# Re-dividing on-chip buffers in the Mamba block: the broadcast B rows move from four resident quarters to three slots, and the decay tile grows from two slots to three

A Trainium2 kernel in raw Bass, reviewed for correctness before it was run.

## The reference

~~~python
import numpy as np
import jax
import jax.numpy as jnp
def _softmax(x, axis=-1):
    return jax.nn.softmax(x, axis=axis)
def _gelu(x):
    return jax.nn.gelu(x, approximate=True)
def _silu(x):
    return jax.nn.silu(x)
def _sigmoid(x):
    return jax.nn.sigmoid(x)
def _layernorm(x, axis=-1, eps=1e-05):
    m = jnp.mean(x, axis=axis, keepdims=True)
    v = jnp.var(x, axis=axis, keepdims=True)
    return (x - m) / jnp.sqrt(v + eps)
def _scatter_add(tgt, idx, src, axis=0):
    return tgt.at[idx].add(src)
def _segment_sum(src, seg, n):
    return jax.ops.segment_sum(src, seg, n)
kernel_name = 'mk_seq_postln_d1_jaxref_r4_fc0ddc'
def setup_inputs(seed: int=0):
    np.random.seed(seed)
    _w = jnp.asarray
    def _L0_attn_setup():
        import jax, jax.numpy as jnp
        import numpy as np
        D_MODEL, D_STATE, D_CONV, D_INNER = (256, 16, 4, 512)
        BATCH, SEQ = (2, 512)
        key = jax.random.key(seed)
        ks = jax.random.split(key, 12)
        s = 0.02
        inp = {'x': jax.random.normal(ks[0], (BATCH, SEQ, D_MODEL), jnp.float32), 'W_in': jax.random.normal(ks[1], (D_MODEL, 2 * D_INNER), jnp.float32) * s, 'b_in': jnp.zeros((2 * D_INNER,), jnp.float32), 'conv_w': jax.random.normal(ks[2], (D_INNER, 1, D_CONV), jnp.float32) * s, 'conv_b': jnp.zeros((D_INNER,), jnp.float32), 'W_x': jax.random.normal(ks[3], (D_INNER, 2 * D_STATE), jnp.float32) * s, 'b_x': jnp.zeros((2 * D_STATE,), jnp.float32), 'W_dt': jax.random.normal(ks[4], (D_INNER, D_INNER), jnp.float32) * s, 'b_dt': jnp.zeros((D_INNER,), jnp.float32), 'A_log': jnp.log(jnp.tile(jnp.arange(1, D_STATE + 1, dtype=jnp.float32), (D_INNER, 1))), 'D': jnp.ones((D_INNER,), jnp.float32), 'W_out': jax.random.normal(ks[5], (D_INNER, D_MODEL), jnp.float32) * s, 'b_out': jnp.zeros((D_MODEL,), jnp.float32)}
        return inp
    _L0_attn_in = _L0_attn_setup()
    def _L0_ffn_setup():
        import jax, jax.numpy as jnp
        import numpy as np
        D_IN, D_HID = (256, 1024)
        def _ternary(key, shape):
            return jax.random.randint(key, shape, -1, 2).astype(jnp.float32)
        def _tlin(x, w, s):
            return jnp.einsum('bsi,oi->bso', x, w) * s
        key = jax.random.key(seed)
        ks = jax.random.split(key, 12)
        inv = lambda fan: 1.0 / np.sqrt(fan).astype(np.float32)
        return {'x': jax.random.normal(ks[0], (4, 512, D_IN), dtype=jnp.float32), 'w1_w': _ternary(ks[1], (D_HID, D_IN)), 'w1_s': jax.random.uniform(ks[2], (D_HID,), dtype=jnp.float32) * inv(D_IN), 'w2_w': _ternary(ks[3], (D_HID, D_IN)), 'w2_s': jax.random.uniform(ks[4], (D_HID,), dtype=jnp.float32) * inv(D_IN), 'h1_w': _ternary(ks[5], (D_HID, D_HID)), 'h1_s': jax.random.uniform(ks[6], (D_HID,), dtype=jnp.float32) * inv(D_HID), 'h2_w': _ternary(ks[7], (D_HID, D_HID)), 'h2_s': jax.random.uniform(ks[8], (D_HID,), dtype=jnp.float32) * inv(D_HID), 'w3_w': _ternary(ks[9], (D_IN, D_HID)), 'w3_s': jax.random.uniform(ks[10], (D_IN,), dtype=jnp.float32) * inv(D_HID)}
    _L0_ffn_in = _L0_ffn_setup()
    _d = {'L0_attn_x': _L0_attn_in['x'], 'L0_attn_W_in': _L0_attn_in['W_in'], 'L0_attn_b_in': _L0_attn_in['b_in'], 'L0_attn_conv_w': _L0_attn_in['conv_w'], 'L0_attn_conv_b': _L0_attn_in['conv_b'], 'L0_attn_W_x': _L0_attn_in['W_x'], 'L0_attn_b_x': _L0_attn_in['b_x'], 'L0_attn_W_dt': _L0_attn_in['W_dt'], 'L0_attn_b_dt': _L0_attn_in['b_dt'], 'L0_attn_A_log': _L0_attn_in['A_log'], 'L0_attn_D': _L0_attn_in['D'], 'L0_attn_W_out': _L0_attn_in['W_out'], 'L0_attn_b_out': _L0_attn_in['b_out'], 'L0_ffn_w1_w': _L0_ffn_in['w1_w'], 'L0_ffn_w1_s': _L0_ffn_in['w1_s'], 'L0_ffn_w2_w': _L0_ffn_in['w2_w'], 'L0_ffn_w2_s': _L0_ffn_in['w2_s'], 'L0_ffn_h1_w': _L0_ffn_in['h1_w'], 'L0_ffn_h1_s': _L0_ffn_in['h1_s'], 'L0_ffn_h2_w': _L0_ffn_in['h2_w'], 'L0_ffn_h2_s': _L0_ffn_in['h2_s'], 'L0_ffn_w3_w': _L0_ffn_in['w3_w'], 'L0_ffn_w3_s': _L0_ffn_in['w3_s']}
    _x0 = _d['L0_attn_x']
    _d['L0_attn_x'] = jax.random.normal(jax.random.fold_in(jax.random.key(seed), 1), (2, 4096, 256), dtype=_x0.dtype)
    del _x0
    return _d
def reference(L0_attn_x, L0_attn_W_in, L0_attn_b_in, L0_attn_conv_w, L0_attn_conv_b, L0_attn_W_x, L0_attn_b_x, L0_attn_W_dt, L0_attn_b_dt, L0_attn_A_log, L0_attn_D, L0_attn_W_out, L0_attn_b_out, L0_ffn_w1_w, L0_ffn_w1_s, L0_ffn_w2_w, L0_ffn_w2_s, L0_ffn_h1_w, L0_ffn_h1_s, L0_ffn_h2_w, L0_ffn_h2_s, L0_ffn_w3_w, L0_ffn_w3_s):
    def _L0_attn_ref(x, W_in, b_in, conv_w, conv_b, W_x, b_x, W_dt, b_dt, A_log, D, W_out, b_out):
        import jax, jax.numpy as jnp
        import numpy as np
        D_MODEL, D_STATE, D_CONV, D_INNER = (256, 16, 4, 512)
        BATCH, SEQ = (2, 512)
        d_inner, d_state = A_log.shape
        d_conv = conv_w.shape[-1]
        bsz, seq_len, _ = x.shape
        xz = x @ W_in + b_in
        xh, z = jnp.split(xz, 2, axis=-1)
        xc = jnp.transpose(xh, (0, 2, 1))
        xc = jax.lax.conv_general_dilated(xc, conv_w, window_strides=(1,), padding=[(d_conv - 1, 0)], dimension_numbers=('NCH', 'OIH', 'NCH'), feature_group_count=d_inner)
        xc = xc + conv_b[None, :, None]
        xh = jax.nn.silu(jnp.transpose(xc, (0, 2, 1)))
        A = -jnp.exp(A_log)
        x_dbl = xh @ W_x + b_x
        Bmat = x_dbl[..., d_state:]
        delta = jax.nn.softplus(xh @ W_dt + b_dt)
        def step(h, inp):
            d_t, b_t, u_t = inp
            dA = jnp.exp(d_t[:, :, None] * A)
            dBu = d_t[:, :, None] * b_t[:, None, :] * u_t[:, :, None]
            h = dA * h + dBu
            return (h, h.sum(-1))
        h0 = jnp.zeros((bsz, d_inner, d_state), x.dtype)
        _, ys = jax.lax.scan(step, h0, (jnp.swapaxes(delta, 0, 1), jnp.swapaxes(Bmat, 0, 1), jnp.swapaxes(xh, 0, 1)))
        y = jnp.swapaxes(ys, 0, 1) + xh * D
        y = y * jax.nn.silu(z)
        return y @ W_out + b_out
    def _L0_ffn_ref(x, w1_w, w1_s, w2_w, w2_s, h1_w, h1_s, h2_w, h2_s, w3_w, w3_s):
        import jax, jax.numpy as jnp
        import numpy as np
        D_IN, D_HID = (256, 1024)
        def _ternary(key, shape):
            return jax.random.randint(key, shape, -1, 2).astype(jnp.float32)
        def _tlin(x, w, s):
            return jnp.einsum('bsi,oi->bso', x, w) * s
        h = jax.nn.silu(_tlin(x, w1_w, w1_s)) * _tlin(x, w2_w, w2_s)
        h = jax.nn.gelu(_tlin(h, h1_w, h1_s), approximate=False)
        h = jax.nn.gelu(_tlin(h, h2_w, h2_s), approximate=False)
        return _tlin(h, w3_w, w3_s)
    x = L0_attn_x
    x = _layernorm(x + _L0_attn_ref(x, L0_attn_W_in, L0_attn_b_in, L0_attn_conv_w, L0_attn_conv_b, L0_attn_W_x, L0_attn_b_x, L0_attn_W_dt, L0_attn_b_dt, L0_attn_A_log, L0_attn_D, L0_attn_W_out, L0_attn_b_out), axis=-1)
    x = _layernorm(x + _L0_ffn_ref(x, L0_ffn_w1_w, L0_ffn_w1_s, L0_ffn_w2_w, L0_ffn_w2_s, L0_ffn_h1_w, L0_ffn_h1_s, L0_ffn_h2_w, L0_ffn_h2_s, L0_ffn_w3_w, L0_ffn_w3_s), axis=-1)
    return x
_drawn_inputs = setup_inputs
def setup_inputs(seed=0):
    import zlib
    import numpy as np
    out = dict(_drawn_inputs(seed))
    spreads = {'L0_attn_b_in': (0.0, 0.8),
     'L0_attn_conv_b': (0.0, 0.8),
     'L0_attn_b_x': (0.0, 0.8),
     'L0_attn_b_dt': (0.0, 0.8),
     'L0_attn_D': (1.0, 0.6),
     'L0_attn_b_out': (0.0, 0.8)}
    factors = {'L0_attn_W_in': 8.0,
     'L0_attn_conv_w': 8.0,
     'L0_attn_W_x': 8.0,
     'L0_attn_W_dt': 8.0,
     'L0_attn_A_log': 8.0,
     'L0_attn_W_out': 8.0,
     'L0_ffn_w1_w': 8.0,
     'L0_ffn_w1_s': 8.0,
     'L0_ffn_w2_w': 8.0,
     'L0_ffn_w2_s': 8.0,
     'L0_ffn_h1_w': 8.0,
     'L0_ffn_h1_s': 8.0,
     'L0_ffn_h2_w': 8.0,
     'L0_ffn_h2_s': 8.0,
     'L0_ffn_w3_w': 8.0,
     'L0_ffn_w3_s': 8.0}
    for name, (base, spread) in spreads.items():
        noise = np.random.default_rng([zlib.crc32(name.encode()), seed]).standard_normal(out[name].shape)
        drawn = base * np.exp(spread * noise) if base else spread * noise
        out[name] = jnp.asarray(drawn.astype(out[name].dtype))
    for name, factor in factors.items():
        out[name] = (out[name] * factor).astype(out[name].dtype)
    return out
~~~

## The kernel before

This version passed the check below.

Parts that the change does not touch are left out, as marked.

~~~python
from contextlib import ExitStack
import concourse.bass as bass
from concourse import mybir
F32 = mybir.dt.float32
F32R = mybir.dt.float32r
ALU = mybir.AluOpType
ACT = mybir.ActivationFunctionType
P = 128
T = 512
TB = T // P
LN_EPS = 1e-5
EXP_LN = "natural_log_exp_and_others"
def mamba_block(nc, w, x, x1, b_scratch):
    NBATCH, SEQ, DM = x.shape
    DI, NS = w["A_log"].shape
    NTAP = w["conv_w"].shape[2]
    G = DI // P
    KM = DM // P
    Q = 4
    NQ = NS // Q
    STEPS = NQ * G
    S = SEQ // T
    NPROJ = 2 * G
    NFRONT = KM + NPROJ + 1 + G
    FB = 3
    DVE_HALVES = (1, 2, 4, 5, 6, 8, 11, 13)
    H_SLOTS = 3
    H_SLOT = [i % H_SLOTS for i in range(STEPS - 1)] + [1]
    H_BEFORE = [max(j for j in range(-STEPS, i) if H_SLOT[j] == H_SLOT[i]) for i in range(STEPS)]
    PROJ_STEPS = (1, 2, 5, 6)
    TAP_STEP = 3
    CONV_STEP = 4
    SILU_STEP = 8
    B_STEP = 9
    DT_STEP = 11
    Y_GROUPS = 2
    OUT_STEPS = (3, 4)
    RES_STEPS = (4, 5)
    NORM_STEP = 7
    ROOT_STEP = 8
    SCALE_STEP = 9
    X_STEP = 10
    assert NBATCH == 2 and NFRONT % FB == 0 and STEPS == 16 and NPROJ == 2 * len(PROJ_STEPS)
    ctx = ExitStack()
    with ctx:
        def sb(name, shape, dt=F32):
            return ctx.enter_context(nc.sbuf_tensor(name, shape, dt))
        def sem(name):
            return ctx.enter_context(nc.semaphore(name))
        w_in = sb("w_in", [P, KM, 2 * DI])
        w_dt = sb("w_dt", [P, G, DI])
        w_b = sb("w_b", [P, G, NS])
        w_out = sb("w_out", [P, G, DM])
        b_in = sb("b_in", [P, NPROJ])
        conv_w = sb("conv_w", [P, G, NTAP])
        conv_b = sb("conv_b", [P, G])
        b_dt = sb("b_dt", [P, G])
        d_skip = sb("d_skip", [P, G])
        b_b = sb("b_b", [NS, 1])
        b_out = sb("b_out", [P, DM])
        a_log = sb("a_log", [P, G, NS])
        a_neg = sb("a_neg", [P, G, NS])
        ident = sb("ident", [P, P])
        x_tok = sb("x_tok", [P, 2, TB, DM])
        xT = sb("xT", [P, KM, T])
        xh_pad = sb("xh_pad", [P, G, NTAP - 1 + T])
        carry = sb("carry", [P, 2, G, NTAP - 1])
        u = sb("u", [P, 2, G, T])
        zs = sb("zs", [P, 2, G, T])
        dt_raw = sb("dt_raw", [P, T])
        dt_exp = sb("dt_exp", [P, T])
        dt_ln = sb("dt_ln", [P, T])
        dt_tmp = sb("dt_tmp", [P, T])
        delta = sb("delta", [P, 2, G, T])
        du = sb("du", [P, 2, G, T])
        b_rows = xT[0:NS, 0, :]
        b_all = sb("b_all", [P, NS, T])
        decay = sb("decay", [P, 2, Q, T])
        drive = sb("drive", [P, 2, Q, T])
        h = sb("h", [P, H_SLOTS, Q, T])
        state = sb("state", [P, 2, G, NS])
        r = sb("r", [P, TB, DM])
        stats = sb("stats", [P, TB, 6])
        mv = sb("mv", [P, TB, 2])
        rs = sb("rs", [P, 4, TB])
        ysum = [ctx.enter_context(nc.psum_tensor(f"ysum{g}", [P, T], F32)) for g in range(G)]
        front = [ctx.enter_context(nc.psum_tensor(f"front{i}", [P, T], F32)) for i in range(FB)]
        attn = ctx.enter_context(nc.psum_tensor("attn", [P, 2, DM], F32))
        weights_in = sem("weights_in")
        ident_zero = sem("ident_zero")
        ident_ready = sem("ident_ready")
        a_ready = sem("a_ready")
        a_exp = sem("a_exp")
        x_loaded = [sem(f"x_loaded{b}") for b in range(2)]
        front_full = sem("front_full")
        front_evac = sem("front_evac")
        first_tap = sem("first_tap")
        conv_done = sem("conv_done")
        carried = sem("carried")
        gates = sem("gates")
        act_chain = sem("act_chain")
        dve_chain = sem("dve_chain")
        delta_done = sem("delta_done")
        du_done = sem("du_done")
        b_stored = sem("b_stored")
        b_loaded = [sem(f"b_loaded{q}") for q in range(NQ)]
        decay_done = sem("decay_done")
        drive_done = sem("drive_done")
        scanned = sem("scanned")
        saved = sem("saved")
        h_summed = sem("h_summed")
# ... lines 112 to 114 left out
        attn_full = sem("attn_full")
        x_used = sem("x_used")
        residual = sem("residual")
        rs_ln = sem("rs_ln")
        var_ready = sem("var_ready")
        x1_ready = sem("x1_ready")
        x1_stored = sem("x1_stored")
        sp_passed = sem("sp_passed")
        dve_passed = sem("dve_passed")
        SOFT = 4
        block = ctx.enter_context(nc.Block())
        weight_loads = [
            (w_in[:], w["W_in"].rearrange("(k p) n -> p k n", p=P)),
            (w_dt[:], w["W_dt"].rearrange("(k p) n -> p k n", p=P)),
            (w_b[:], w["W_x"].rearrange("(k p) n -> p k n", p=P)[:, :, NS:2 * NS]),
            (w_out[:], w["W_out"].rearrange("(k p) n -> p k n", p=P)),
            (b_in[:], w["b_in"].rearrange("(k p) -> p k", p=P)),
# ... lines 132 to 134 left out
            (d_skip[:], w["D"].rearrange("(k p) -> p k", p=P)),
            (b_b[:], w["b_x"].rearrange("(n o) -> n o", o=1)[NS:2 * NS, :]),
            (b_out[:], w["b_out"].rearrange("(o n) -> o n", o=1).broadcast_to([P, DM])),
            (a_log[:], w["A_log"].rearrange("(k p) n -> p k n", p=P)),
        ]
        WEIGHTS = 16 * len(weight_loads)
        def for_tiles(eng, body):
            for b in range(2):
                body(0, b)
            with eng.Fori(1, S - 1) as s:
                for b in range(2):
                    body(s, b)
            for b in range(2):
                body(S - 1, b)
        def is_first(s, b):
            return isinstance(s, int) and s == 0 and b == 0
        def is_last(s, b):
            return isinstance(s, int) and s == S - 1 and b == 1
        def wait(eng, semaphore, value):
            if not (isinstance(value, int) and value <= 0):
                eng.wait_ge(semaphore, value)
        @block.sync
        def _(sp):
            for dst, src in weight_loads:
                sp.dma_start(dst, src, allow_slow_non_contiguous=True).then_inc(weights_in, 16)
            def load_x(s, b):
                sp.dma_start(x_tok[:, b], x[b, bass.ds(s * T, T), :].rearrange("(c p) d -> p c d", p=P)
                             ).then_inc(x_loaded[b], 16)
            def move_b(n, between=lambda: None):
                for q in range(NQ):
                    wait(sp, b_loaded[q], 16 * n)
                wait(sp, front_evac, NFRONT * n + KM + NPROJ + 1)
                sp.dma_start(b_scratch, b_rows).then_inc(b_stored, 16)
                wait(sp, b_stored, 16 * n + 16)
                sp.sem_inc(sp_passed, 1)
                for q in range(NQ):
                    if q == NQ - 1:
                        between()
                    wait(sp, drive_done, 2 * (STEPS * (n - 1) + (q + 1) * G))
                    sp.dma_start(b_all[:, q * Q:(q + 1) * Q, :],
                                 b_scratch[q * Q:(q + 1) * Q, :].rearrange("(o n) t -> o n t", o=1)
                                 .broadcast_to([P, Q, T])).then_inc(b_loaded[q], 16)
            def store_x1(s, b, n):
                wait(sp, x1_ready, TB * n + TB)
                sp.sem_inc(sp_passed, 1)
                sp.dma_start(x1[b, bass.ds(s * T, T), :].rearrange("(c p) d -> p c d", p=P), r[:]
                             ).then_inc(x1_stored, 16)
            load_x(0, 0)
            load_x(0, 1)
            move_b(0)
            def tile(s, b):
                n = 2 * s + b
                if not is_first(s, b):
                    store_x1(s if b == 1 else s - 1, 1 - b, n - 1)
                if is_last(s, b):
                    return
                def next_x():
                    if not (isinstance(s, int) and s == S - 1):
                        wait(sp, x_used, n + 1)
                        sp.sem_inc(sp_passed, 1)
                        load_x(s + 1, b)
                move_b(n + 1, next_x)
            for_tiles(sp, tile)
            store_x1(S - 1, 1, 2 * S - 1)
            sp.wait_ge(x1_stored, 16 * 2 * S)
        @block.gpsimd
        def _(pool):
            nc.gpsimd.memset(ident[:], 0.0).then_inc(ident_zero, 1)
            pool.wait_ge(ident_zero, 1)
            nc.gpsimd.affine_select(out=ident[:], in_=ident[:], compare_op=ALU.not_equal, fill=1.0,
                                    base=0, pattern=[[-1, P]], channel_multiplier=1).then_inc(ident_ready, 1)
            def tile(s, b):
                n = 2 * s + b
                for q in range(NQ):
                    pool.wait_ge(b_loaded[q], 16 * n + 16)
                    for g in range(G):
                        i = q * G + g
                        if q == 0:
                            pool.wait_ge(du_done, G * n + g + 1)
                        for k in range(0, Q, 2):
                            wait(pool, scanned, Q * (STEPS * n + i - 2) + k + 2)
                            nc.gpsimd.tensor_tensor(
                                drive[:, i % 2, k:k + 2], b_all[:, q * Q + k:q * Q + k + 2, :],
                                du[:, b, g:g + 1, :].broadcast_to([P, 2, T]), ALU.mult
                            ).then_inc(drive_done, 1)
            for_tiles(pool, tile)
        @block.scalar
        def _(act):
            act.wait_ge(weights_in, WEIGHTS)
            act.preload_act_table_set(EXP_LN)
            nc.scalar.activation(a_neg[:], a_log[:], ACT.Exp).then_inc(a_exp, 1)
            def evacuate(n, i, dst, bias=None):
                act.wait_ge(front_full, NFRONT * n + i + 1)
                rows = dst.shape[0]
                if bias is None:
                    nc.scalar.copy(dst, front[i % FB][:rows, :]).then_inc(front_evac, 1)
                else:
                    nc.scalar.activation(dst, front[i % FB][:rows, :], ACT.Identity, bias=bias
                                         ).then_inc(front_evac, 1)
            def front_part(n, b, i, half):
                if i == 0:
                    wait(act, b_stored, 16 * n)
                    evacuate(n, half, xT[:, half, :])
                elif i in PROJ_STEPS:
                    first = 2 * PROJ_STEPS.index(i)
                    if first == G:
                        wait(act, attn_full, 2 * (n - 1))
                    j = first + half
                    if j < G:
                        if j == 0:
# ... lines 245 to 248 left out
                elif i in (TAP_STEP, TAP_STEP + 1):
# ... lines 250 to 253 left out
                    nc.scalar.activation(u[:, b, g, :], xh_pad[:, g, 0:T], ACT.Identity,
                                         bias=conv_b[:, g:g + 1], scale=conv_w[:, g, 0:1]
                                         ).then_inc(first_tap, 1)
                elif i == SILU_STEP and half == 1:
                    act.wait_ge(front_evac, NFRONT * n + KM + NPROJ)
                    nc.scalar.activation(zs[:, b], zs[:, b], ACT.Silu).then_inc(gates, 1)
                    act.wait_ge(conv_done, G * n + G)
                    nc.scalar.activation(u[:, b], u[:, b], ACT.Silu).then_inc(gates, 1)
                    act.preload_act_table_set(EXP_LN)
                elif i == B_STEP and half == 1:
                    evacuate(n, KM + NPROJ, b_rows, b_b[:])
                elif DT_STEP <= i < DT_STEP + G and half == 1:
                    g = i - DT_STEP
                    wait(act, delta_done, G * n + g)
                    evacuate(n, KM + NPROJ + 1 + g, dt_raw[:], b_dt[:, g:g + 1])
                    act.wait_ge(front_evac, NFRONT * n + KM + NPROJ + 2 + g)
                    link = SOFT * (G * n + g)
                    nc.scalar.activation(dt_ln[:], dt_raw[:], ACT.Abs).then_inc(act_chain, 1)
                    act.wait_ge(act_chain, link + 1)
                    nc.scalar.activation(dt_exp[:], dt_ln[:], ACT.Exp, scale=-1.0).then_inc(act_chain, 1)
                    act.wait_ge(act_chain, link + 2)
                    nc.scalar.activation(dt_tmp[:], dt_exp[:], ACT.Identity, bias=1.0).then_inc(act_chain, 1)
                    nc.scalar.activation(dt_ln[:], dt_exp[:], ACT.Ln, bias=1.0).then_inc(act_chain, 1)
            for i in range(STEPS):
                for half in range(2):
                    front_part(0, 0, i, half)
            def tail_part(n, i):
                if i == ROOT_STEP:
                    act.wait_ge(var_ready, n + 1)
                    nc.scalar.activation(rs[:, 1], rs[:, 0], ACT.Ln).then_inc(rs_ln, 1)
                    act.wait_ge(rs_ln, 2 * n + 1)
                    nc.scalar.activation(rs[:, 2], rs[:, 1], ACT.Exp, scale=-0.5).then_inc(rs_ln, 1)
            def tile(s, b):
                n = 2 * s + b
                for q in range(NQ):
                    for g in range(G):
                        i = q * G + g
                        if q == 0:
                            act.wait_ge(delta_done, G * n + g + 1)
                        wait(act, scanned, Q * (STEPS * n + i - 1))
                        if is_first(s, b) and i == 0:
                            act.wait_ge(a_ready, 1)
                        for k in range(Q):
                            st = q * Q + k
                            nc.scalar.activation(decay[:, i % 2, k], delta[:, b, g, :], ACT.Exp,
                                                 scale=a_neg[:, g, st:st + 1]).then_inc(decay_done, 1)
                            if k % 2 == 1 and i >= 1 and not is_last(s, b):
                                front_part(n + 1, 1 - b, i - 1, k // 2)
                        if not is_first(s, b):
                            tail_part(n - 1, i)
                if not is_last(s, b):
                    for half in range(2):
                        front_part(n + 1, 1 - b, STEPS - 1, half)
            for_tiles(act, tile)
            tail_part(2 * S - 1, ROOT_STEP)
        @block.tensor
        def _(pe):
            def free_bank(n, i):
                wait(pe, front_evac, NFRONT * n + i - FB + 1)
            def front_part(n, b, i, s_next):
                if i == 0:
                    pe.wait_ge(x_loaded[b], 16 * s_next + 16)
                    for k in range(KM):
                        free_bank(n, k)
                        for c in range(TB):
                            mm = nc.tensor.transpose(front[k % FB][:, c * P:(c + 1) * P],
                                                     x_tok[:, b, c, k * P:(k + 1) * P], ident[:])
                        mm.then_inc(front_full, 1)
                elif i in PROJ_STEPS:
                    if i == 1:
                        pe.wait_ge(front_evac, NFRONT * n + KM)
                    first = 2 * PROJ_STEPS.index(i)
# ... lines 326 to 331 left out
                elif i == B_STEP:
# ... lines 333 to 335 left out
                    for k in range(G):
                        mm = nc.tensor.matmul(front[m % FB][:NS, :], w_b[:, k, :], u[:, b, k, :],
                                              start=(k == 0), stop=(k == G - 1))
                    mm.then_inc(front_full, 1)
# ... lines 340 to 359 left out
            pe.wait_ge(ident_ready, 1)
            for i in range(STEPS):
                front_part(0, 0, i, 0)
            def tile(s, b):
                n = 2 * s + b
                for q in range(NQ):
                    for g in range(G):
                        i = q * G + g
                        if not is_last(s, b):
                            front_part(n + 1, 1 - b, i, s + b)
                        if i in DVE_HALVES:
                            pe.wait_ge(halved, len(DVE_HALVES) * n + DVE_HALVES.index(i) + 1)
                            states = [h[:, H_SLOT[i], k, :] for k in range(Q // 2)]
                        else:
                            pe.wait_ge(scanned, Q * (STEPS * n + i + 1))
                            states = [h[:, H_SLOT[i], k, :] for k in range(Q)]
                        if q == 0:
                            wait(pe, y_evac, G * (n - 1) + g + 1)
                        for k, hk in enumerate(states):
                            mm = nc.tensor.matmul(ysum[g][:], ident[:], hk, start=(q == 0 and k == 0),
                                                  stop=(q == NQ - 1 and k == len(states) - 1))
                        mm.then_inc(h_summed, 1)
                        if not is_first(s, b):
                            tail_part(n - 1, 1 - b, i)
            for_tiles(pe, tile)
# ... lines 385 to 387 left out
        def _(dve):
# ... lines 389 to 391 left out
            nc.vector.memset(carry[:], 0.0).then_inc(carried, 1)
            nc.vector.tensor_scalar(a_neg[:], a_neg[:], -1.0, None, ALU.mult).then_inc(a_ready, 1)
            def front_part(n, b, i, chain):
                if i == 0:
# ... lines 396 to 411 left out
                if DT_STEP + 1 <= i < DT_STEP + 1 + G:
# ... lines 413 to 416 left out
                    nc.vector.scalar_tensor_tensor(dt_ln[:], dt_raw[:], 0.0, dt_ln[:],
                                                   ALU.max, ALU.add).then_inc(dve_chain, 1)
                    chain[0] += 2
                    dve.wait_ge(dve_chain, chain[0])
                    nc.vector.tensor_tensor(delta[:, b, g, :], dt_ln[:], dt_exp[:], ALU.subtract
                                            ).then_inc(delta_done, 1)
                    dve.wait_ge(delta_done, G * n + g + 1)
                    nc.vector.tensor_tensor(du[:, b, g, :], delta[:, b, g, :], u[:, b, g, :], ALU.mult
                                            ).then_inc(du_done, 1)
            def tail_part(n, b, i, chain):
                for g in range(Y_GROUPS * i, min(Y_GROUPS * (i + 1), G)):
                    dve.wait_ge(h_summed, STEPS * n + STEPS)
                    nc.vector.scalar_tensor_tensor(u[:, b, g, :], u[:, b, g, :], d_skip[:, g:g + 1], ysum[g][:],
                                                   ALU.mult, ALU.add).then_inc(y_evac, 1)
                    dve.wait_ge(y_evac, G * n + g + 1)
                    nc.vector.tensor_tensor(zs[:, b, g, :], u[:, b, g, :], zs[:, b, g, :], ALU.mult).then_inc(y_done, 1)
                if i in RES_STEPS:
                    half = RES_STEPS.index(i)
                    dve.wait_ge(attn_full, 2 * n + half + 1)
                    dve.wait_ge(x_used, n + 1)
                    part = r[:, 2 * half:2 * half + 2, :]
                    nc.vector.tensor_tensor(part, attn[:], part, ALU.add).then_inc(residual, 1)
                if i == NORM_STEP:
# ... lines 440 to 443 left out
                    dve.wait_ge(dve_chain, chain[0])
                    dve.sem_inc(dve_passed, 1)
                    for c in range(TB):
                        nc.vector.bn_aggr(mv[:, c], stats[:, c]).then_inc(dve_chain, 1)
                    chain[0] += TB
                    dve.wait_ge(dve_chain, chain[0])
                    nc.vector.tensor_scalar(rs[:, 0], mv[:, :, 1], LN_EPS, None, ALU.add).then_inc(var_ready, 1)
                if i == SCALE_STEP:
                    dve.wait_ge(rs_ln, 2 * n + 2)
# ... lines 453 to 461 left out
                    nc.vector.tensor_tensor(rs[:, 3], rs[:, 1], rs[:, 2], ALU.mult).then_inc(dve_chain, 1)
                    chain[0] += 1
                    dve.wait_ge(dve_chain, chain[0])
                    for c in range(TB):
                        nc.vector.tensor_scalar(r[:, c], r[:, c], mv[:, c, 0:1], rs[:, 3, c:c + 1],
                                                ALU.subtract, ALU.mult).then_inc(x1_ready, 1)
            FRONT_LINKS = G * (NTAP - 2) + 2 * G
            TAIL_LINKS = 2 * TB + 4
            chain = [0]
            for i in range(STEPS):
                front_part(0, 0, i, chain)
            assert chain[0] == FRONT_LINKS
            def tile(s, b):
                n = 2 * s + b
                start = FRONT_LINKS * (n + 1) + TAIL_LINKS * (0 if is_first(s, b) else (n - 1))
                chain = [start]
                for q in range(NQ):
                    for g in range(G):
                        i = q * G + g
                        wait(dve, h_summed, STEPS * n + H_BEFORE[i] + 1)
                        if q == 0 and g == 0:
                            dve.wait_ge(saved, 1 + STEPS * (n - 1) if not is_first(s, b) else 1)
                        for k in range(Q):
                            st = q * Q + k
                            if k % 2 == 0:
                                dve.wait_ge(drive_done, 2 * (STEPS * n + i) + k // 2 + 1)
                            dve.wait_ge(decay_done, Q * (STEPS * n + i) + k + 1)
                            nc.vector.tensor_tensor_scan(h[:, H_SLOT[i], k, :], decay[:, i % 2, k, :],
                                                         drive[:, i % 2, k, :], state[:, b, g, st:st + 1],
                                                         ALU.mult, ALU.add).then_inc(scanned, 1)
                        dve.wait_ge(scanned, Q * (STEPS * n + i + 1))
                        nc.vector.tensor_copy(state[:, b, g, q * Q:(q + 1) * Q], h[:, H_SLOT[i], :, T - 1]
                                              ).then_inc(saved, 1)
                        if i in DVE_HALVES:
                            dve.wait_ge(saved, STEPS * n + i + 2)
                            slot = H_SLOT[i]
                            nc.vector.tensor_tensor(h[:, slot, 0:Q // 2, :], h[:, slot, 0:Q // 2, :],
                                                    h[:, slot, Q // 2:Q, :], ALU.add).then_inc(halved, 1)
                        if not is_first(s, b):
                            tail_part(n - 1, 1 - b, i, chain)
                        if not is_last(s, b):
                            front_part(n + 1, 1 - b, i, chain)
                        if i == X_STEP:
                            wait(dve, x1_stored, 16 * n)
                            nc.vector.tensor_tensor(r[:], x_tok[:, b],
                                                    b_out[:].rearrange("p (o d) -> p o d", o=1)
                                                    .broadcast_to([P, TB, DM]), ALU.add).then_inc(x_used, 1)
            for_tiles(dve, tile)
            chain = [FRONT_LINKS * 2 * S + TAIL_LINKS * (2 * S - 1)]
            for i in range(STEPS):
                tail_part(2 * S - 1, 1, i, chain)
def ffn_block(nc, w, x1, out):
    NBATCH, SEQ, DM = x1.shape
    H = w["h1_w"].shape[0]
    KM = DM // P
    KH = H // P
    S = SEQ // T
    NT = NBATCH * S
    SET = 4
    STAGES = 6
    RAW = 4
    HALF = KH // 2
    OUT = HALF + 4
    NSETS = OUT + 1
    assert NSETS % 2 == 1 and HALF == SET and TB == 4 and KM == 2
    shapes = (("w1_w", KM, H), ("w2_w", KM, H), ("h1_w", KH, H), ("h2_w", KH, H), ("w3_w", KH, DM))
    pieces = [(name, o, kb) for name, kb, n_out in shapes for o in range(n_out // P)]
    TURNS = sum((kb + SET - 1) // SET for _, _, kb in pieces)
    ctx = ExitStack()
    with ctx:
        def sb(name, shape, dt=F32, stack=ctx):
            return stack.enter_context(nc.sbuf_tensor(name, shape, dt))
        def sem(name):
            return ctx.enter_context(nc.semaphore(name))
# ... lines 536 to 565 left out
        bank = [ctx.enter_context(nc.psum_tensor(f"bank{i}", [P, T], F32)) for i in range(2 * SET)]
# ... lines 567 to 574 left out
        class Sems:
            def __init__(self, tag):
# ... lines 577 to 599 left out
                self.y_stored = mode_sem("y_stored")
                self.sp_passed = mode_sem("sp_passed2")
                self.dve_passed = mode_sem("dve_passed2")
        sems_split, sems_whole = Sems("split"), Sems("whole")
        block = ctx.enter_context(nc.Block())
        def wait(eng, semaphore, value):
            if not (isinstance(value, int) and value <= 0):
                eng.wait_ge(semaphore, value)
        def for_tiles(eng, body):
# ... lines 609 to 615 left out
        def is_last(s, b):
            return isinstance(s, int) and s == S - 1 and b == 1
        def banks(i, b):
            h = (i + b) % 2
# ... lines 620 to 666 left out
        @block.sync
        def _(sp):
            for dst, src in ((s1, "w1_s"), (s2, "w2_s"), (s_h1, "h1_s"), (s_h2, "h2_s")):
                sp.dma_start(dst[:], w[src].rearrange("(k p) -> p k", p=P),
                             allow_slow_non_contiguous=True).then_inc(scales_in, 16)
            sp.dma_start(s3[:], w["w3_s"].rearrange("(o n) -> o n", o=1).broadcast_to([P, DM])
                         ).then_inc(scales_in, 16)
            sp_weights(split, sems_split)
            def program(m, q, parts):
                def load_x(s, b):
                    sp.dma_start(x_tok[:, b], x1[b, bass.ds(s * T, T), :].rearrange("(c p) d -> p c d", p=P)
                                 ).then_inc(q.x_loaded[b], 16)
                def tile(s, b):
                    n = 2 * s + b
                    sp.wait_ge(q.y_ready, TB * n + TB)
                    sp.sem_inc(q.sp_passed, 1)
                    sp.dma_start(out[b, bass.ds(s * T, T), :].rearrange("(c p) d -> p c d", p=P), r[:]
                                 ).then_inc(q.y_stored, 16)
                    if not (isinstance(s, int) and s == S - 1):
                        load_x(s + 1, b)
                load_x(0, 0)
                load_x(0, 1)
                for_tiles(sp, tile)
                sp.wait_ge(q.y_stored, 16 * NT)
            by_mode(sp, program)
        @block.gpsimd
        def _(pool):
# ... lines 694 to 698 left out
        def _(pe):
# ... lines 700 to 705 left out
            def program(m, q, parts):
                GATE_SETS = range(HALF)
                def free_set(n, i):
                    before, tile = (i - 2, n) if i >= 2 else (i - 2 + NSETS, n - 1)
                    if before in GATE_SETS:
                        wait(pe, q.dve_evac, (HALF + 1) * tile + before + 1)
                    elif before == OUT:
                        wait(pe, q.dve_evac, (HALF + 1) * tile + HALF + 1)
                    else:
                        wait(pe, q.act_evac, 4 * tile + before - HALF + 1)
                def product(dst, lhs, rhs, k, last_k):
                    for v in range(parts):
                        mm = nc.tensor.matmul(dst, lhs(v), rhs(v), start=(k == 0 and v == 0),
                                              stop=(k == last_k and v == parts - 1))
                    return mm
                def turn_x(b, s, target):
# ... lines 722 to 730 left out
                def tile(s, b):
                    n = 2 * s + b
                    pe.wait_ge(q.xT_ready, KM * n + KM)
                    for i in range(HALF):
                        free_set(n, i)
                        for j in range(SET):
                            name, o = ("w1_w", "w2_w")[j % 2], 2 * i + j // 2
                            for k in range(KM):
                                mm = product(banks(i, b)[j][:],
                                             lambda v: m[name][:, k, o * P:(o + 1) * P],
                                             lambda v: m["xT"][:, v, k, :], k, KM - 1)
                        mm.then_inc(q.set_full, 1)
                    for layer, (name, src) in enumerate((("h1_w", "a"), ("h2_w", "b"))):
                        for half in range(2):
                            i = HALF + 2 * layer + half
                            free_set(n, i)
                            for k in range(KH):
                                if half == 0:
                                    block_ready(n, layer, k)
                                for j in range(SET):
                                    o = half * SET + j
                                    mm = product(banks(i, b)[j][:],
                                                 lambda v: m[name][:, k, o * P:(o + 1) * P],
                                                 lambda v: m[src][:, v, k, :], k, KH - 1)
                            mm.then_inc(q.set_full, 1)
                    free_set(n, OUT)
                    if not is_last(s, b):
                        turn_x(1 - b, s + b, banks(OUT, b)[2:4])
                    for k in range(KH):
                        block_ready(n, 2, k)
                        for c in range(TB):
                            for v in range(parts):
                                mm = nc.tensor.matmul(
                                    banks(OUT, b)[c // 2][:, (c % 2) * DM:(c % 2 + 1) * DM],
                                    m["a"][:, v, k, c * P:(c + 1) * P], m["w3_w"][:, k, :],
                                    start=(k == 0 and v == 0 and c % 2 == 0),
                                    stop=(k == KH - 1 and v == parts - 1), skip_group_check=True)
                    mm.then_inc(q.set_full, 1)
                def block_ready(n, layer, k):
# ... lines 770 to 779 left out
        def _(act):
            act_weights(split, sems_split)
            act.wait_ge(scales_in, 16 * 5)
            def program(m, q, parts):
                def tile(s, b):
# ... lines 785 to 788 left out
                    for i in range(HALF):
                        act.wait_ge(q.set_full, NSETS * n + i + 1)
                        for j in range(2):
                            o = 2 * i + j
                            wait(act, q.gated, KH * n + o - 1)
                            nc.scalar.activation(gate[:, j], banks(i, b)[2 * j][:], ACT.Silu,
                                                 scale=s1[:, o:o + 1]).then_inc(q.gate_ready, 1)
                        if parts == 2 and i > 0:
                            for j in range(2):
                                gate_high(2 * i - 2 + j)
# ... lines 799 to 801 left out
                    for layer, (dst, scale) in enumerate((("b", s_h1), ("a", s_h2))):
                        for half in range(2):
# ... lines 804 to 819 left out
                            act.wait_ge(q.raw, 2 * KH * n + KH * layer + half * SET + SET)
                            act.sem_inc(q.act_evac, 1)
                    act.wait_ge(q.var_ready, n + 1)
                    nc.scalar.activation(rs[:, 1], rs[:, 0], ACT.Sqrt).then_inc(q.root, 1)
# ... lines 824 to 826 left out
        def _(dve):
# ... lines 828 to 838 left out
            dve.wait_ge(count_full, 1)
            nc.vector.tensor_scalar(flag[:], bank[0][0:1, 0:1], 0.0, None, ALU.not_equal).then_inc(flag_ready, 1)
            dve.wait_ge(scales_in, 16 * 5)
            def program(m, q, parts):
                LINKS = 2 * TB + 1
# ... lines 844 to 859 left out
                def tile(s, b):
# ... lines 861 to 864 left out
                    for i in range(HALF):
# ... lines 866 to 874 left out
                        dve.wait_ge(q.gated, KH * n + 2 * i + 2)
                        dve.sem_inc(q.dve_evac, 1)
                        if parts == 2 and i > 0:
                            for j in range(2):
                                gate_low(2 * i - 2 + j)
                    if parts == 2:
                        for o in range(KH - 2, KH):
                            gate_low(o)
                        for layer, dst in ((1, "b"), (2, "a")):
                            for o in range(KH):
                                if layer == 2 and o == SET and not is_last(s, b):
                                    x_parts(n + 1, banks(OUT, b)[2:4])
                                dve.wait_ge(q.raw, 2 * KH * n + KH * (layer - 1) + o + 1)
                                dve.wait_ge(q.high, 3 * KH * n + KH * layer + o + 1)
                                low(n, layer, o, m[dst])
                    elif not is_last(s, b):
                        x_parts(n + 1, banks(OUT, b)[2:4])
                    link = LINKS * n
# ... lines 893 to 912 left out
                    link = link + 2 * TB
                    nc.vector.tensor_scalar(rs[:, 0], mv[:, :, 1], LN_EPS, None, ALU.add).then_inc(q.var_ready, 1)
                    dve.wait_ge(q.root, n + 1)
                    nc.vector.reciprocal(rs[:, 2], rs[:, 1]).then_inc(q.chain, 1)
# ... lines 917 to 923 left out
def build(nc, ins, out):
    x = ins["L0_attn_x"]
    NBATCH, SEQ, DM = x.shape
    NS = ins["L0_attn_A_log"].shape[1]
    x1 = nc.dram_tensor("x1_scratch", (NBATCH, SEQ, DM), F32).ap()
    b_scratch = nc.dram_tensor("b_scratch", (NS, T), F32).ap()
    mamba_block(nc, {k[len("L0_attn_"):]: v for k, v in ins.items() if "attn" in k}, x, x1, b_scratch)
    ffn_block(nc, {k[len("L0_ffn_"):]: v for k, v in ins.items() if "ffn" in k}, x1, out)
_OUT = ((2, 4096, 256), "float32")
def kernel(**inputs):
# ... lines 934 to 939 left out
    for name in inputs:
        a = _np.ascontiguousarray(inputs[name])
        arrays[f"in_{name}"] = a
        ins[name] = nc.dram_tensor(f"in_{name}", a.shape, _mybir.dt.from_np(a.dtype), kind="ExternalInput").ap()
    out = nc.dram_tensor("out_0", _OUT[0], _mybir.dt.from_np(_np.dtype(_OUT[1])), kind="ExternalOutput").ap()
# ... lines 945 to 948 left out
~~~

## The change

The change keeps SBUF use constant while letting ScalarE run one more step ahead of the scans. `b_all` shrinks from sixteen rows to three slots of four, with quarters 1 and 3 sharing a slot through `B_SLOT = (0, 1, 2, 1)`. The freed space gives `decay` a third slot, indexed by the `H_SLOT` table that `h` already uses. The SP program is split into `store_b` and `load_b`, so that quarter 3 of a tile is fetched inside that tile, once quarter 1 has been consumed.

~~~diff
--- before.py
+++ after.py
@@ -23,8 +23,10 @@
     NPROJ = 2 * G
     NFRONT = KM + NPROJ + 1 + G
     FB = 3
     DVE_HALVES = (1, 2, 4, 5, 6, 8, 11, 13)
+    B_SLOTS = 3
+    B_SLOT = (0, 1, 2, 1)
     H_SLOTS = 3
     H_SLOT = [i % H_SLOTS for i in range(STEPS - 1)] + [1]
     H_BEFORE = [max(j for j in range(-STEPS, i) if H_SLOT[j] == H_SLOT[i]) for i in range(STEPS)]
     PROJ_STEPS = (1, 2, 5, 6)
@@ -73,10 +75,10 @@
         dt_tmp = sb("dt_tmp", [P, T])
         delta = sb("delta", [P, 2, G, T])
         du = sb("du", [P, 2, G, T])
         b_rows = xT[0:NS, 0, :]
-        b_all = sb("b_all", [P, NS, T])
-        decay = sb("decay", [P, 2, Q, T])
+        b_all = sb("b_all", [P, B_SLOTS * Q, T])
+        decay = sb("decay", [P, H_SLOTS, Q, T])
         drive = sb("drive", [P, 2, Q, T])
         h = sb("h", [P, H_SLOTS, Q, T])
         state = sb("state", [P, 2, G, NS])
         r = sb("r", [P, TB, DM])
@@ -159,42 +161,46 @@
                 sp.dma_start(dst, src, allow_slow_non_contiguous=True).then_inc(weights_in, 16)
             def load_x(s, b):
                 sp.dma_start(x_tok[:, b], x[b, bass.ds(s * T, T), :].rearrange("(c p) d -> p c d", p=P)
                              ).then_inc(x_loaded[b], 16)
-            def move_b(n, between=lambda: None):
+            def load_b(n, q):
+                before = max(j for j in range(-NQ, q) if B_SLOT[j] == B_SLOT[q])
+                wait(sp, drive_done, 2 * (STEPS * n + (before + 1) * G))
+                sp.dma_start(b_all[:, B_SLOT[q] * Q:(B_SLOT[q] + 1) * Q, :],
+                             b_scratch[q * Q:(q + 1) * Q, :].rearrange("(o n) t -> o n t", o=1)
+                             .broadcast_to([P, Q, T])).then_inc(b_loaded[q], 16)
+            def store_b(n):
                 for q in range(NQ):
                     wait(sp, b_loaded[q], 16 * n)
                 wait(sp, front_evac, NFRONT * n + KM + NPROJ + 1)
                 sp.dma_start(b_scratch, b_rows).then_inc(b_stored, 16)
                 wait(sp, b_stored, 16 * n + 16)
                 sp.sem_inc(sp_passed, 1)
-                for q in range(NQ):
-                    if q == NQ - 1:
-                        between()
-                    wait(sp, drive_done, 2 * (STEPS * (n - 1) + (q + 1) * G))
-                    sp.dma_start(b_all[:, q * Q:(q + 1) * Q, :],
-                                 b_scratch[q * Q:(q + 1) * Q, :].rearrange("(o n) t -> o n t", o=1)
-                                 .broadcast_to([P, Q, T])).then_inc(b_loaded[q], 16)
             def store_x1(s, b, n):
                 wait(sp, x1_ready, TB * n + TB)
                 sp.sem_inc(sp_passed, 1)
                 sp.dma_start(x1[b, bass.ds(s * T, T), :].rearrange("(c p) d -> p c d", p=P), r[:]
                              ).then_inc(x1_stored, 16)
             load_x(0, 0)
             load_x(0, 1)
-            move_b(0)
+            store_b(0)
+            for q in (0, 2, 1):
+                load_b(0, q)
             def tile(s, b):
                 n = 2 * s + b
+                load_b(n, 3)
                 if not is_first(s, b):
                     store_x1(s if b == 1 else s - 1, 1 - b, n - 1)
                 if is_last(s, b):
                     return
-                def next_x():
-                    if not (isinstance(s, int) and s == S - 1):
-                        wait(sp, x_used, n + 1)
-                        sp.sem_inc(sp_passed, 1)
-                        load_x(s + 1, b)
-                move_b(n + 1, next_x)
+                store_b(n + 1)
+                load_b(n + 1, 0)
+                load_b(n + 1, 2)
+                if not (isinstance(s, int) and s == S - 1):
+                    wait(sp, x_used, n + 1)
+                    sp.sem_inc(sp_passed, 1)
+                    load_x(s + 1, b)
+                load_b(n + 1, 1)
             for_tiles(sp, tile)
             store_x1(S - 1, 1, 2 * S - 1)
             sp.wait_ge(x1_stored, 16 * 2 * S)
         @block.gpsimd
@@ -213,9 +219,9 @@
                             pool.wait_ge(du_done, G * n + g + 1)
                         for k in range(0, Q, 2):
                             wait(pool, scanned, Q * (STEPS * n + i - 2) + k + 2)
                             nc.gpsimd.tensor_tensor(
-                                drive[:, i % 2, k:k + 2], b_all[:, q * Q + k:q * Q + k + 2, :],
+                                drive[:, i % 2, k:k + 2], b_all[:, B_SLOT[q] * Q + k:B_SLOT[q] * Q + k + 2, :],
                                 du[:, b, g:g + 1, :].broadcast_to([P, 2, T]), ALU.mult
                             ).then_inc(drive_done, 1)
             for_tiles(pool, tile)
         @block.scalar
@@ -289,14 +295,14 @@
                     for g in range(G):
                         i = q * G + g
                         if q == 0:
                             act.wait_ge(delta_done, G * n + g + 1)
-                        wait(act, scanned, Q * (STEPS * n + i - 1))
+                        wait(act, scanned, Q * (STEPS * n + H_BEFORE[i] + 1))
                         if is_first(s, b) and i == 0:
                             act.wait_ge(a_ready, 1)
                         for k in range(Q):
                             st = q * Q + k
-                            nc.scalar.activation(decay[:, i % 2, k], delta[:, b, g, :], ACT.Exp,
+                            nc.scalar.activation(decay[:, H_SLOT[i], k], delta[:, b, g, :], ACT.Exp,
                                                  scale=a_neg[:, g, st:st + 1]).then_inc(decay_done, 1)
                             if k % 2 == 1 and i >= 1 and not is_last(s, b):
                                 front_part(n + 1, 1 - b, i - 1, k // 2)
                         if not is_first(s, b):
@@ -485,9 +491,9 @@
                             st = q * Q + k
                             if k % 2 == 0:
                                 dve.wait_ge(drive_done, 2 * (STEPS * n + i) + k // 2 + 1)
                             dve.wait_ge(decay_done, Q * (STEPS * n + i) + k + 1)
-                            nc.vector.tensor_tensor_scan(h[:, H_SLOT[i], k, :], decay[:, i % 2, k, :],
+                            nc.vector.tensor_tensor_scan(h[:, H_SLOT[i], k, :], decay[:, H_SLOT[i], k, :],
                                                          drive[:, i % 2, k, :], state[:, b, g, st:st + 1],
                                                          ALU.mult, ALU.add).then_inc(scanned, 1)
                         dve.wait_ge(scanned, Q * (STEPS * n + i + 1))
                         nc.vector.tensor_copy(state[:, b, g, q * Q:(q + 1) * Q], h[:, H_SLOT[i], :, T - 1]
~~~

## The check

The check is the build for the chip, then a run in the instruction-level simulator with its race detector on. The run must end, and the outputs must be finite and agree with the reference within bounds. The ways it can end:

A. it passes
B. a data race: two accesses to the same memory (SBUF, PSUM or DRAM) that nothing orders, a PSUM bank conflict among them
C. a semaphore race: a wait that different increments can meet, or an increment or clear that is not ordered with a wait and can change what the wait sees
D. deadlock or hang: instructions wait on each other for ever, whether the build finds the cycle, the simulator stops, or the run times out
E. NaN or inf turns up in an output or on the way
F. wrong values: finite, but they differ from the reference by more than the check allows
G. a read of memory that was never written or still holds another tile's data, or an access out of bounds
H. the build refuses the kernel: no space, an operand or instruction that the hardware rules do not allow, or a check of the builder such as low-precision accumulation
I. the chip stops the program with an error

## The review, before the run

**`b_all` slots.** The only visible reader is Pool's `drive` multiply, which indexes `B_SLOT[q] * Q + k`. SP's loads are the only writer. `before` gives:
- q=0: j=-4, so for tile n+1 the wait is 2(16n+4).
- q=2: j=-2, wait 2(16n+12).
- q=1: j=-1, wait 2(16n+16).
- q=3 of tile n: j=1, wait 2(16n+8).

Pool adds two to `drive_done` per step, so each value means the slot's last reader has finished. Slot 1 alternates q1(n), q3(n), q1(n+1), and each load waits for the reads before it. Pool waits for `b_loaded[q]` before reading, so two loads of one slot are ordered as well. In the preamble the values are at most 0 and are skipped. After the q=3 wait of 2(16n+8), the later 2(16n+4) is already met, which is harmless with `wait_ge`.

**`b_scratch`.** `store_b(n + 1)` waits for every `b_loaded[q]` at 16(n+1). That includes quarter 3, which `load_b(n, 3)` issues earlier in the same body. The store cannot overtake a load, and each `b_loaded[q]` has one DMA in flight. `load_b(n + 1, 3)` runs in the next body, but SP passed `b_stored` in this one.

**Deadlock.** SP now opens tile n by waiting for Pool to finish step 7.
- Pool needs quarters 0 and 1 for that, both issued before the body.
- x for tile n+1 was loaded in body n-1 or the preamble.
- `b_stored` at 16(n+1), which ScalarE needs at front step 0, was reached there too.
- DVE first needs SP at `X_STEP` 10, for `x1_stored`. SP issues that store after step 7 and after `x1_ready` at step 9.
- `load_b(n + 1, 1)` waits for Pool's step 15, and `load_x` is issued before it.
- The last tile issues quarter 3 and then returns. Tile 2S-2 has already issued the other three quarters.

**`decay`.** Slots are 0,1,2,…,2 and then 1 for step 15. `H_BEFORE` is -4, -1, -2, 0, 1, … 11, 13. ScalarE waits for all four scans of the slot's last user, and the scan reads the same `H_SLOT[i]`. The wraparound holds: step 0 follows step 12, step 1 follows step 15, and step 2 follows step 14.

**Least trusted place: order that the old `scanned` wait gave by accident.** ScalarE used to know step i-2 was scanned; it now generally knows only i-3. Its other writes need checking.
- `u[:, 1-b, g]`: DVE's `tail_part` still uses groups 0,1 at step 0 and 2,3 at step 1. The taps run on ScalarE at steps 4 and 5. If g advances two per step, groups 0,1 are written after the step 1 scans and 2,3 after the step 2 scans. Each follows its tail in DVE order, so the order survives without an explicit `y_done` wait. The lines that compute g and wait are not shown, which leaves some doubt.
- `xh_pad`: evacuation starts at ScalarE step 2. Even the old wait covered only the step 0 scans, which come before DVE's front step 0. Any hazard with that step already needed an explicit wait. ScalarE waited for the earlier convolution through `conv_done`.
- `zs`: explicit `attn_full`. `xT` and `b_rows`: explicit `b_stored`. `dt_*`: explicit `delta_done`. `rs`: explicit `var_ready`.
- `delta` and `du`: DVE has waited for `decay_done` and `drive_done` of the older tile before overwriting.

**Other safe points.**
- `drive` keeps two slots and its old wait.
- `load_x` still follows `x_used` and the `front_evac` wait.
- SBUF is unchanged: `b_all` loses 4×512×4 = 8 KiB per partition and `decay` gains 8 KiB.
- Slice shapes [P, 4, T] and [P, 2, T] match their operands.
- No PSUM bank assignment changes.
- Arithmetic and its order are unchanged, so numerics match the version before.

Chances: A 0.87, B 0.06, C 0.01, D 0.02, E 0.005, F 0.015, G 0.005, H 0.01, I 0.005.

Forecast: A

## The result

The version passed the check.

## Why

The version passed the check. The reasons below are read from the code. No run with a part removed is shown, so each slip named here is not run.

**Two quarters in one `b_all` slot.** Quarters 1 and 3 share slot 1. `load_b` finds the last user of a slot with `before = max(j for j in range(-NQ, q) if B_SLOT[j] == B_SLOT[q])` and waits on `drive_done`. Pool adds two per step, so 2(16n + 8) means that all eight steps of quarters 0 and 1 in tile n are finished. Quarter 3 of tile n waits for exactly that value. Quarter 1 of tile n+1 waits for 2(16n + 16), the end of quarter 3. Pool also waits `b_loaded[q]` before reading, so each load into the slot lands before the next one starts. Had quarter 3 kept the old style of wait, which looks one tile back, it could have overwritten quarter 1 before Pool had finished multiplying it.

**The place of `load_b(n, 3)`.** It is the first call in the SP body. Later in that body, `store_b(n + 1)` runs `wait(sp, b_loaded[q], 16 * n)` with its argument n+1, so it needs `b_loaded[3]` at 16(n+1). Only `load_b(n, 3)` raises it that far. With the two calls swapped, SP would wait for a DMA that it issues itself further on, and would hang. As written, the store also cannot overwrite `b_scratch` before quarter 3 has been read. The last body issues quarter 3 before its `return`.

SP's new first wait needs Pool to pass step 7. Of the four quarters, Pool needs only 0 and 1 for that, and both were issued earlier. DVE first depends on this SP body at `X_STEP`, step 10.

**Three `decay` slots.** The writer and the reader both index `H_SLOT[i]`, and ScalarE waits `Q * (STEPS * n + H_BEFORE[i] + 1)`. The table gives -4, -1, -2, 0, and so on up to 11, then 13. Each wait covers all four scans of the slot's last user, across the tile boundary too. A plain `i % 3` index with the same wait table would break there. Step 15 would take slot 0, while step 0 of the next tile waits in that table for step 12 of this tile. ScalarE also knows of step 13 through the wait of step 15 and, as far as the lines shown tell, of step 14 through `delta_done`, but no wait shown covers step 15. It could then overwrite a slot that step 15 still reads.

**Order that the older wait gave as a side effect.** At step 4 ScalarE used to know that step 2 was scanned; now it knows step 1. This matters for `u[:, 1-b]`, which DVE's tail uses for groups 0 and 1 after the scans of step 0, and for groups 2 and 3 after those of step 1. ScalarE writes the first taps at its steps 4 and 5, when the scans of steps 1 and 2 are known to be finished. If two groups go to each tap step, each write follows its tail through DVE's queue order, with no step to spare. A fourth `decay` slot with a correspondingly looser wait would use that order up, for groups 2 and 3 at least, unless an explicit wait stands in the lines left out.

**Space.** `b_all` falls from 32 to 24 KiB per partition and `decay` rises from 16 to 24 KiB, so the total is unchanged.

**Not settled.** Lines 245 to 248, 250 to 253 and 396 to 411 are left out. Whether the taps carry their own wait, and what guards `xh_pad`, cannot be read here. Whether the extra slot saves time is not shown either.

## On a chip

No chip run is shown, so real engine and DMA timing remains untried; the slot reuse does wait on semaphores rather than on timing. Each `b_loaded[q]` has one DMA in flight and is awaited at a full multiple of 16, which is what the Trainium skill's page "DMA: Bandwidth & Descriptors" asks for. If the taps have no wait for the `u` tail in the lines left out, that order rests on VectorE finishing its instructions in program order; the skill's page "TensorE: Matmul & The Clock Gate" states in its queue depths that VectorE's queue is strictly first in, first out.

## The review in hindsight

The review was right. The deciding step was to put numbers on both new reuse rules: the four `before` values for `b_all`, with 2(16n+8) for quarter 3, and the `H_BEFORE` list for `decay` with its wraparound. It then placed `load_b(n, 3)` ahead of `store_b(n + 1)` in the SP body, which closes the hang and the `b_scratch` overwrite together.

It also asked what else the older `scanned` wait had been ordering. It worked `u` through step by step and marked as an assumption that "g advances two per step", since those lines are not printed. It did not say that the remaining margin there is zero, although its own step counts show it.

## What to carry to other kernels

When a buffer loses slots, compute for each load the last reader of its slot and compare the wait value with that reader's count, the wrap to the next tile included. When a load moves within an engine's program, check that no earlier line of the same engine waits for its completion. When a wait is loosened, list every other write of the engine that stood behind it, and find what orders each one now. A slot table that writer, reader and wait all share keeps the three in step.
